# A change to a kernel

A Trainium2 kernel in raw Bass. Each change is traced through the code before it is run; then its result is given, and at the end why.

## The inputs

From the reference program:

~~~python
kernel_name = 'mk_xattn_ffn_d4_seqx_r8_1cff67'
~~~

The reference program's inputs, by name, type and shape:

~~~text
x: float32 [2, 256, 512]
ctx_4096: float32 [2, 512, 512]
mask_BxSxS2_ff0: float32 [2, 256, 512]
mask_SxS2_bk0: bool [256, 512]
L0_xattn_wq: float32 [512, 4096]
L0_xattn_wk: float32 [512, 1024]
L0_xattn_wv: float32 [512, 1024]
L0_xattn_wo: float32 [4096, 512]
L0_ffn_w12: float32 [1024, 512]
L0_ffn_b12: float32 [1024]
L0_ffn_w3: float32 [512, 512]
L0_ffn_b3: float32 [512]
L1_xattn_Wq: float32 [1536, 512]
L1_xattn_Wk: float32 [384, 512]
L1_xattn_Wv: float32 [384, 512]
L1_xattn_Wo: float32 [512, 1536]
L1_ffn_W_base: float32 [512, 512]
L1_ffn_b_base: float32 [512]
L1_ffn_W_router: float32 [8, 512]
L1_ffn_b_router: float32 [8]
L1_ffn_lora_A: float32 [8, 512, 16]
L1_ffn_lora_B: float32 [8, 16, 512]
L2_xattn_Wq: float32 [512, 4096]
L2_xattn_Wk: float32 [512, 512]
L2_xattn_Wv: float32 [512, 512]
L2_xattn_Wo: float32 [4096, 512]
L2_ffn_A: float32 [64, 16, 512]
L2_ffn_B: float32 [64, 512, 16]
L2_ffn_Wr: float32 [64, 512]
L3_xattn_w_q: float32 [512, 512]
L3_xattn_w_k: float32 [128, 512]
L3_xattn_w_v: float32 [128, 512]
L3_xattn_w_out: float32 [512, 512]
L3_ffn_W1: float32 [2048, 512]
L3_ffn_b1: float32 [2048]
L3_ffn_W2: float32 [512, 2048]
L3_ffn_b2: float32 [512]
~~~

## The kernel

This version passes the check below. Parts that the changes do not touch are left out, as marked.

~~~python
from contextlib import ExitStack
import numpy as np
import concourse.bass as bass
from concourse import mybir
ALU = mybir.AluOpType
ACT = mybir.ActivationFunctionType
AX = mybir.AxisListType
F32 = mybir.dt.float32
F32R = mybir.dt.float32r
BF16 = mybir.dt.bfloat16
F16 = mybir.dt.float16
U8 = mybir.dt.uint8
P = 128
B, SQ, SK, D = 2, 256, 512, 512
T = B * SQ
C = B * SK
DK = D // P
TT = T // P
HG = 4
# ... lines 20 to 22 left out
FFN_H = 2048
# ... lines 24 to 30 left out
        self.scale = float(hd) ** -0.5
        self.packed = hd == 96
        self.ahead = self_keys
        self.qt = 3 if self.packed else HG
# ... lines 35 to 38 left out
TILES = 2 * B * HG
UNITS = B * HG
P_SCALE, V_SCALE = 2.0 ** 15, 2.0 ** 14
V_LEAST = 1e-30
PIPE = TILES + 4
def program(nc, A, out):
    ctx = ExitStack()
    with ctx:
# ... lines 47 to 49 left out
        def at(name, shape, dt, kb):
            return nc.alloc_sbuf_tensor_at(name, shape, dt, offset=base + int(kb * KB))
        def sem(name):
            return ctx.enter_context(nc.semaphore(name))
# ... lines 54 to 57 left out
        W = {"q": [at("wq_hi", [P, 4, 512], F32R, 64), at("wq_lo", [P, 4, 512], F32R, 72)],
# ... lines 59 to 63 left out
        ident = at("ident", [P, P], F32, 116)
# ... lines 65 to 70 left out
        nmax = at("nmax", [P, TILES], F32, 116.8125)
        rsum = at("rsum", [P, TILES], F32, 116.875)
        rinv = at("rinv", [P, TILES], F32, 116.9375)
        R0 = 117.5
# ... lines 75 to 79 left out
        def attention_space(l):
# ... lines 81 to 88 left out
            s.q = [[take(f"q{i}_{n}", [P, HG, T], F32R) for n in ("hi", "lo")] for i in range(2)]
            s.k = [take("k_hi", [P, B, l.keys], F32R), take("k_lo", [P, B, l.keys], F32R)]
            s.v = take("v", [P, B, 2 * l.kt, l.hd], F16)
            s.pt = take("pt", [P, 3, 2, 2 * l.kt, P], F16)
            s.ab = take("ab", [P, 3, 2, l.keys], F16)
            s.vs = take("vs", [P, B, l.keys], F32)
            s.vab = take("vab", [P, B, 2, l.keys], F16)
            if l.rope:
                s.cos, s.sin = take("cos", [P, SK], F32), take("sin", [P, SK], F32)
                s.ra, s.rb = take("ra", [P, 2, 512], F32), take("rb", [P, 2, 512], F32)
                s.mask = take("mask", [P, TT, SK], F32)
# ... lines 100 to 111 stand in the diff
        l3o = at("l3_o", [P, 2, SQ], F32, R0 + 86)
        l3r = at("l3_r", [P, 2, SQ], F32, R0 + 88)
        vmax = at("v_max", [P, B, 2], F32, 117.03125)
        vlim = at("v_limit", [P, B], F32, 117.0625)
        vdiv = at("v_divisor", [P, B], F32, 117.09375)
        vrec = at("v_inverse", [P, 2, B], F32, 117.125)
        vout = at("v_out_scale", [P, 2, B], F32, 117.15625)
# ... lines 119 to 150 left out
        HT = FFN_H // P
        q_w2 = at("q_w2", [P, HT, D], BF16, 32)
        q_w1 = [at(f"q_w1_{i}", [P, 2, FFN_H], BF16, kb) for i, kb in enumerate((48, 96))]
# ... lines 154 to 158 left out
        q_b1 = at("q_b1", [P, HT], F32, 61.25)
# ... lines 160 to 174 left out
        w1_ints = nc.dram_tensor("first_weight_rounded", (P, DK, FFN_H), BF16, kind="Internal").ap()
        w2_ints = nc.dram_tensor("second_weight_rounded", (P, HT, D), BF16, kind="Internal").ap()
# ... lines 177 to 187 left out
        ps_s = ctx.enter_context(nc.psum_tensor("ps_s", [P, 4, 512], F32))
        ps_t = [ctx.enter_context(nc.psum_tensor(f"ps_t{i}", [P, 512], F32)) for i in range(3)]
        ps_o = ctx.enter_context(nc.psum_tensor("ps_o", [P, 512], F32))
        turn_banks = [ps_t[0], ps_t[1], ps_t[2], ps_o]
        ring = [ps_s[:, i, :] for i in range(4)]
# ... lines 193 to 195 left out
        s_lay = sem("layer_consts_in")
# ... lines 197 to 208 left out
        w_in = {r: sem(f"w_{r}_in") for r in ("q", "kv", "o", "f")}
        w_rdy = {r: sem(f"w_{r}_split") for r in ("q", "kv", "o", "f")}
# ... lines 211 to 213 left out
        s_link = sem("dve_chain")
# ... lines 215 to 244 left out
        s_wout = [sem("even_rounded_rows_stored"), sem("odd_rounded_rows_stored")]
        s_wback = [sem("first_weight_rounded_in"), sem("second_weight_rounded_in")]
        s_out = sem("stored")
# ... lines 248 to 252 left out
        START = {}
# ... lines 254 to 286 left out
        def load(sp, role, n, src, before, parts=P, cols=512, tiles=4):
            if before is not None:
                sp.wait_ge(w_rdy[before[0]], before[1] * 8)
            sp.dma_start(RAW[role][0:parts, 0:tiles, 0:cols], src).then_inc(w_in[role], 16)
# ... lines 291 to 301 left out
        def split(pool, role, n, used, piece, parts=P, cols=512, flat=False):
# ... lines 303 to 306 left out
            w, hi, lo = (a[:, :, :].rearrange("p a n -> p (a n)")[:, piece * cols:(piece + 1) * cols] if flat else
# ... lines 308 to 429 left out
        def hi_act(e, dst, src, g, scale=1.0):
            e.wait_ge(g_full, g + 1)
            e.activation(dst, src, ACT.Copy, scale=scale).then_inc(g_hi, 1)
        def lo_dve(e, dst, hi, src, hin, scale=1.0):
# ... lines 434 to 573 left out
        row_maxima, row_rounding = RowMaxima(), RowRounding()
        class Attention:
# ... lines 576 to 592 left out
                def job(name, g, slots):
                    kind, i = name[0].lower(), int(name[1])
                    j = Job(len(self.jobs), kind, g, i, name[0].isupper(), slots[-1])
                    self.jobs.append(j)
                    for part, k in enumerate(slots):
                        self.parts.setdefault(k, []).append((j, part))
                    self.ended.setdefault(j.end, []).append(j)
# ... lines 600 to 852 left out
            def bank(self, j):
                return (ring[3] if self.l.rope else ps_t[0][:, :], ps_t[2][:, :])[j.n % 2]
# ... lines 855 to 993 left out
                def attend(u):
                    b = u // HG % B
                    if u % HG == 0 and u // UNITS % l.kv_every == 0:
                        e.wait_ge(s_vT[b], 16 * (c.sets + u // UNITS // l.kv_every + 1))
                    for t in (2 * u, 2 * u + 1):
                        n = c.tile + t
                        e.wait_ge(s_pT[n % 3], 16 * (n // 3 + 1))
                    if u >= 1:
                        e.wait_ge(s_olo, c.unit + u)
                    o = ps_o[0:hd, 0:SQ].rearrange("p (t q) -> p t q", t=2)
                    for kk in range(l.kt):
                        mm = passes(e, o, [sp.v[:, b, part + kk, :] for part in (0, l.kt)],
                                    [sp.pt[:, u % 3, :, part + kk, :] for part in (0, l.kt)], kk == 0, kk == l.kt - 1)
                    mm.then_inc(s_pv, 1)
# ... lines 1008 to 1018 left out
            def act(self, e):
                l, c, sp = self.l, self.c, self.s
                hd = l.hd
                for k in self.slots:
# ... lines 1023 to 1044 left out
                    for kv, b in self.sets.get(k, ()):
# ... lines 1046 to 1048 left out
                        e.activation(sp.vab[0:hd, b, 0, :], sp.vs[0:hd, b, :], ACT.Copy,
                                     scale=vrec[0:hd, kv % 2, b:b + 1]).then_inc(s_va, 1)
                    if 0 <= k < self.N:
                        i = k % TILES
                        e.wait_ge(s_max, c.tile + k + 1)
                        e.activation(self.scores_out(k), self.scores_out(k), ACT.Exp, bias=nmax[:, i:i + 1],
                                     scale=-1.0 if l.rope else 1.0, accum_out=rsum[:, i:i + 1]).then_inc(s_exp, 1)
                    if self.rounding:
                        self.rounding.act_spread(e, k, self.row_piece_at, self.row_bank)
                    for j in self.ended.get(k - 2, ()):
                        if j.rope is not None:
                            e.wait_ge(s_ra, j.rope + 1)
                            e.activation(self.qk_tile(j, 0), sp.ra[:, j.rope % 2, :], ACT.Copy,
                                         scale=l.scale if j.kind == "q" else 1.0).then_inc(g_hi, 1)
                    u = self.unit_at(k)
                    if u is not None:
                        kv, b = u // UNITS // l.kv_every, u // HG % B
                        e.wait_ge(s_pv, c.unit + u + 1)
                        e.activation(self.o_planes(u, hd)[0], ps_o[0:hd, 0:SQ], ACT.Copy,
                                     scale=vout[0:hd, kv % 2, b:b + 1]).then_inc(s_ohi, 1)
            def dve(self, e, link):
                l, c, sp = self.l, self.c, self.s
                hd = l.hd
                def largest(k):
                    g, i = k // TILES, k % TILES
                    b, qt = i // (2 * HG), i % 2
# ... lines 1075 to 1081 left out
                def values_scale(j):
                    e.wait_ge(s_kept, c.kept + j.kept + 1)
                    e.tensor_reduce(vmax[0:hd, j.i, int(j.own):int(j.own) + 1], self.kept(j), AX.X, ALU.max,
                                    apply_absolute_value=True).then_inc(g_free, 1)
# ... lines 1086 to 1184 left out
        s_f0e, s_f0s, s_f0hi, s_f0lo = (sem(f"f0_{n}") for n in ("exp", "bias_negated", "hi", "lo"))
# ... lines 1186 to 1195 left out
        def f0_pool(e):
            e.wait_ge(w_in["o"], c0.o * 16 + 16)
            e.wait_ge(g_full, c0.g - 4)
            for j in range(4):
                w, hi, lo = (a[:, :, j * P:(j + 1) * P] for a in (raw_big, *W["o"]))
# ... lines 1201 to 1225 left out
        def f0_act(e):
            for j in range(4):
# ... lines 1228 to 1231 left out
                e.activation(f0_e[:, j % 2, :], ring_of(2 * j, c0), ACT.Exp, bias=f0_nb[:, j:j + 1],
                             scale=-1.0).then_inc(s_f0e, 1)
# ... lines 1234 to 1337 left out
        def f2_pe(e):
# ... lines 1339 to 1355 left out
            for half, (role, n) in enumerate((("f", 2), ("o", c2.o + 2))):
                e.wait_ge(w_rdy[role], 8 * n)
# ... lines 1358 to 1367 left out
        def f2_act(e):
            for t in range(TT):
                e.wait_ge(s_f2m, 1)
                e.activation(f2_g[:, t, :], f2_s[:, t, :], ACT.Exp, bias=f2_nm[:, t:t + 1]).then_inc(s_f2e, 1)
            for half in range(2):
                turn_act(e, c2.g + 9 + 4 * half, c2.hi + 4 * half, f2_h[half], banks_at(c2.g + 9 + 4 * half))
        def f2_dve(e, link):
            e.wait_ge(s_f2r, 1)
            e.tensor_copy(f2_tok[0:64, 0, 0, :], ps_t[0][0:64, :]).then_inc(s_f2c, 1)
# ... lines 1377 to 1400 left out
                                    ring_of(n, c2).rearrange("p (k r) -> p k r", r=16),
                                    f2_g[:, t, 32 * half:32 * half + 32].unsqueeze(2).to_broadcast([P, 32, 16]),
                                    ALU.mult).then_inc(g_free, 1)
            for half in range(2):
# ... lines 1405 to 1412 stand in the diff
                self.n, self.kind, self.blk, self.i, self.slots, self.end = n, kind, blk, i, slots, slots[-1]
                self.hi = None
            def bank(self):
                if self.n < 4 or self.n == 5:
                    return ring[self.n % 4 if self.n < 4 else 0]
                return ring[0] if self.n == L3_JOBS - 1 else ps_t[2][:, :]
        def l3_plan():
            jobs = []
# ... lines 1421 to 1427 stand in the diff
                job("q", 0, m, *([m - 7] * 4))
            in_quad("v", 1, 0, 0)
            in_quad("k", 1, 0, 1)
            for m in range(4):
                in_quad("q", 1, m, 3 + m)
            for blk in (2, 3):
                first = 8 * (blk - 1)
                in_quad("k", blk, 0, first)
                in_quad("o", blk - 2, 0, first + 2)
                in_quad("o", blk - 2, 1, first + 3)
                for m in range(4):
# ... lines 1439 to 1475 stand in the diff
            e.dma_start(raw_kv[:, :, 192:256], A["l3_wkv"][1][:, :, 128:192]).then_inc(w_in["kv"], 16)
            load(e, "q", c3.q, A["l3_wq"][0], ("o", c3.o))
            e.wait_ge(g_full, c2.g)
            e.dma_start(l3m8[:, :, :], A["l3_mask"]).then_inc(s_lay, 16)
            e.dma_start(l3sel[:, :], A["l3_sel"]).then_inc(s_lay, 16)
# ... lines 1481 to 1488 stand in the diff
                w = raw_kv[:, piece, 0:cols]
                hi, lo = W["kv"][0][:, piece, 0:cols], W["kv"][1][:, piece, 0:cols]
                e.tensor_tensor(hi, w, one[:, 0:1].to_broadcast([P, cols]), ALU.mult).then_inc(w_rdy["kv"], 1)
                e.wait_ge(w_rdy["kv"], 8 * (c3.kv + which) + 2 * piece + 1)
                e.tensor_tensor(lo, w, hi.bitcast(F32), ALU.subtract).then_inc(w_rdy["kv"], 1)
        def l3_pool_first(e):
            e.wait_ge(g_full, c2.g + 1)
# ... lines 1496 to 1502 stand in the diff
                    split_all(e, "o", c3.o, None)
                if k == 16:
                    e.wait_ge(s3["job_full"], find3["k", 1, 0].n + 1)
                    l3_split_kv(e, 1, 128)
                if k == 33:
                    e.wait_ge(s3["job_full"], find3["q", 1, 3].n + 1)
                if 33 <= k < 37:
                    split(e, "q", c3.q + 1, None, k - 33)
                if k == 82:
                    e.wait_ge(s3["job_full"], find3["o", 1, 1].n + 1)
                if 82 <= k < 86:
                    split(e, "o", c3.o + 1, None, k - 82)
                if k == 96:
                    e.wait_ge(s3["job_full"], find3["q", 3, 3].n + 1)
                if 96 <= k < 100:
                    split(e, "q", c3.q + 2, None, k - 96)
                if k % 8 == 1 and 0 <= k - 9 < N3:
                    u = (k - 9) // 8
# ... lines 1521 to 1535 stand in the diff
                    e.wait_ge(s3["scaled"], u + 1)
                    if blk >= 2:
                        e.wait_ge(s3["job_full"], find3["o", blk - 2, 1].n + 1)
                    e.tensor_tensor(hi, l3o[:, u % 2, :], one[:, 0:1].to_broadcast([P, SQ]), ALU.mult).then_inc(s3["ohi"], 1)
                    e.wait_ge(s3["ohi"], u + 1)
                    e.tensor_tensor(lo, l3o[:, u % 2, :], hi.bitcast(F32), ALU.subtract).then_inc(s3["olo"], 1)
                if k == 118:
                    norms[7].pool_half(e, 0)
# ... lines 1544 to 1549 stand in the diff
                    e.wait_ge(w_rdy["o"], 8 * (c3.o + j.blk // 2 + 1))
                e.wait_ge(s3["olo"], 4 * j.blk + part + 1)
                t = 2 * (j.blk % 2) + j.i
                mm = passes(e, o, planes(l3ot, slice(None), part, slice(t * P, (t + 1) * P)),
                            planes(W["o"], slice(None), part, slice(None)), part == 0, part == 3)
            elif j.kind == "q":
                b = j.blk % 2
                if part == 0:
                    e.wait_ge(w_rdy["q"], 8 * (c3.q + j.blk // 2 + 1))
# ... lines 1559 to 1562 left out
            else:
                b = j.blk % 2
                if part == 0:
                    e.wait_ge(w_rdy["kv"], 8 * (c3.kv + 1 + (j.kind == "k" and j.blk >= 2)))
                c = P if j.kind == "v" else 0
                mm = passes(e, o, planes(W["kv"], slice(None), part, slice(c, c + P)),
                            planes(cT, slice(None), part, slice(b * SK, (b + 1) * SK)), part == 0, part == DK - 1)
            if part == 3:
                mm.then_inc(s3["job_full"], 1)
        def l3_pe_first(e):
            for j in jobs3[0:2]:
                for part in range(4):
                    if part == 0:
                        last = c3.g - 8
# ... lines 1577 to 1612 stand in the diff
                if k % 4 == 0 and 0 <= k < N3:
# ... lines 1614 to 1643 stand in the diff
            def job_out(j):
                e.wait_ge(s3["job_full"], j.n + 1)
                if j.kind == "k":
                    if j.blk >= 2:
                        e.wait_ge(s3["S"], 32 * (j.blk - 1))
                    e.activation(l3y[j.blk % 2][0][:, :], j.bank(), ACT.Copy).then_inc(s3["job_hi"], 1)
                elif j.kind == "q":
                    if j.hi >= 2:
# ... lines 1652 to 1683 stand in the diff
                    c = k % TILES
# ... lines 1685 to 1692 stand in the diff
                    e.wait_ge(s3["job_hi"], j.hi + 1)
                    y = l3y[j.blk % 2]
                    e.tensor_tensor(y[1][:, :], j.bank(), y[0][:, :].bitcast(F32), ALU.subtract).then_inc(s3["job_out"], 1)
                elif j.kind == "q":
                    e.wait_ge(s3["job_hi"], j.hi + 1)
                    e.scalar_tensor_tensor(out=l3x[j.blk % 2][:, j.i, :], in0=j.bank()[:, 0:SQ], scalar=l3sel[:, 0:1],
                                           in1=l3t[:, j.hi % 2, :].bitcast(F32), op0=ALU.mult, op1=ALU.add)\
# ... lines 1700 to 1706 stand in the diff
                    if j.blk >= 2:
                        e.wait_ge(s3["job_out"], find3["o", j.blk - 2, j.i].n + 1)
                    e.tensor_tensor(x[:, t, :], j.bank(), x[:, t, :], ALU.add).then_inc(s3["job_out"], 1)
                    if j.blk >= 2 and t < TT - 1:
                        e.wait_ge(s3["job_out"], j.n + 1)
                        e.bn_stats(st[:, t, :], x[:, t, :])
            def largest(i):
# ... lines 1714 to 1722 stand in the diff
            e.tensor_scalar(l3selq[:, 0:1], l3sel[:, 1:2], 0.25, None, ALU.mult).then_inc(s3["sel"], 1)
            link(e.tensor_scalar(l3mask[:, :, :], l3m8[:, :, :], -1.0, -NEG, ALU.add, ALU.mult))
            job_out(jobs3[0])
            for k in slots3:
                if k == 122:
# ... lines 1728 to 1746 stand in the diff
                    e.wait_ge(s3["exp"], 8 * u + 8)
# ... lines 1748 to 1760 stand in the diff
                    e.wait_ge(s3["job_out"], find3["o", 2, 1].n + 1)
                    norms[7].dve_stats(e, link, 0)
            e.wait_ge(s3["job_out"], L3_JOBS)
        cf = START["f3"]
        s4 = {n: sem(f"f3_{n}") for n in ("x_mask", "x_kept",
                                         "out_full", "out_kept", "int_full", "int_out", "row_full", "row_out", "largest", "diag",
                                         "x_int", "summed", "masks", "h_scaled", "h_int", "h_int_dve", "kept_max", "magnitude", "x_magnitude", "hi", "lo", "used", "acc", "finished", "added", "dequantised", "outliers_added",
                                         "x_staged")}
        INT_BEHIND = {7: 0, 9: 1, 11: 2, 12: 3, 13: 4, 14: 5}
        EARLY = len(INT_BEHIND)
        DVE_TILES = (0, 3, 6, 9, 12, 15)
# ... lines 1772 to 1801 stand in the diff
                else:
                    e.wait_ge(s4["finished"], t + 1 - sum(p < t for p in POOL_OUT))
                e.dma_start(out[t // 2, t % 2 * P:(t % 2 + 1) * P, :], x[:, t, :]).then_inc(s_out, 16)
            e.wait_ge(s_out, 16 * TT)
        def f3_split(e, cc, piece):
            role = "qo"[cc % 2]
            n = (cf.q, cf.o)[cc % 2] + cc // 2
            if piece == 0:
                e.wait_ge(w_in[role], 16 * n + 16)
            w = raw_of(cc)[:, piece, :]
            hi, lo = W[role][0][:, piece, :], W[role][1][:, piece, :]
            e.tensor_tensor(hi, w, one[:, 0:1].to_broadcast([P, 512]), ALU.mult).then_inc(w_rdy[role], 1)
            e.wait_ge(w_rdy[role], 8 * n + 2 * piece + 1)
            e.tensor_tensor(lo, w, hi.bitcast(F32), ALU.subtract).then_inc(w_rdy[role], 1)
        def f3_pool(e):
            for cc in range(1, 8):
                if cc == 1:
                    e.wait_ge(s3["job_full"], L3_JOBS)
                elif cc < 6:
                    e.wait_ge(s4["out_full"], 4 * (cc - 1))
                else:
                    e.wait_ge(s4["used"], 4 * (cc - 5))
                for piece in range(4):
                    f3_split(e, cc, piece)
# ... lines 1826 to 1836 stand in the diff
                e.activation(xT[0][:, d, :], xF[:, d, :], ACT.Copy, scale=q_mo[:, d:d + 1]).then_inc(g_hi, 1)
            for d in range(DK):
                e.wait_ge(g_full, cf.g - 4 + d + 1)
                e.activation(xF[:, d, :], last_norm_banks[d], ACT.Copy).then_inc(s4["x_kept"], 1)
# ... lines 1841 to 1843 left out
        def f3_norm_dve(e, link):
            def lo(d):
                e.wait_ge(g_hi, START["ln7"].hi + d + 1)
                e.scalar_tensor_tensor(out=xT[1][:, d, :], in0=xF[:, d, :], scalar=q_mo[:, d:d + 1],
                                       in1=xT[0][:, d, :].bitcast(F32), op0=ALU.mult, op1=ALU.subtract).then_inc(g_free, 1)
# ... lines 1849 to 1856 left out
        def f3_pe(e):
# ... lines 1858 to 1861 left out
            def spread(o, scales):
# ... lines 1863 to 1865 left out
            def out_first(j):
                chunk, role = j // 4, "qo"[(j // 4) % 2]
                if j % 4 == 0:
                    e.wait_ge(w_rdy[role], 8 * ((cf.q, cf.o)[chunk % 2] + chunk // 2 + 1))
                if j >= 2:
                    e.wait_ge(s4["out_kept"], j - 1)
                for d in range(DK):
                    if j == 0:
                        e.wait_ge(g_free, cf.g - 3 + d)
# ... lines 1875 to 1877 left out
            def int_first(j):
                if j == 0:
                    e.wait_ge(s_wback[0], 32)
# ... lines 1881 to 1887 left out
            def out_second(hb):
                cc, role = 4 + hb // 4, "qo"[(hb // 4) % 2]
# ... lines 1890 to 2086 left out
        def _(e):
# ... lines 2088 to 2107 left out
        def _(e):
# ... lines 2109 to 2140 left out
        def _(e):
# ... lines 2142 to 2161 left out
        def _(e):
# ... lines 2163 to 2189 left out
        def _(e):
            links = [0]
            def link(ins):
                links[0] += 1
                ins.then_inc(s_link, 1)
                e.wait_ge(s_link, links[0])
# ... lines 2196 to 2257 left out
    a["l3_wq"] = groups(wq.T, 2)
# ... lines 2259 to 2262 left out
    lo = (np.arange(128) % 32 >= 16).astype(np.float32)
    a["l3_sel"] = np.stack([lo * np.float32(0.25), 1 - 2 * lo], 1).astype(np.float32)
    a["f3_w1"] = groups(i["L3_ffn_W1"].T, 4)
# ... lines 2266 to 2279 left out
    A = {k[3:]: nc.dram_tensor(k, v.shape, _mybir.dt.from_np(v.dtype), kind="ExternalInput").ap() for k, v in arrays.items()}
# ... lines 2281 to 2284 left out
~~~

## The check

Each version is built for the chip and then run in the instruction-level simulator with its race detector on. The run must end, and the outputs must be finite and agree with the reference within bounds. A version can fail by a data race, a semaphore race, a deadlock, NaN or inf, wrong values, a read of memory that it has not written, or a refusal by the build. The simulator fills memory that was never written with NaN and refuses most reads of bytes that still belong to an earlier tile.

## Change 1, to the kernel above

~~~diff
--- before.py
+++ after.py
@@ -100,12 +100,18 @@
             return s
         SP = {l.name: attention_space(l) for l in (L0, L1, L2)}
         l3x = [at(f"l3_x{i}", [P, 4, SQ], F32R, R0 + 4 * i) for i in range(2)]
-        l3pt = [[at(f"l3_pt{i}_{n}", [P, 4, SQ], F32R, R0 + 8 + 8 * i + 4 * j) for j, n in enumerate(("hi", "lo"))]
-                for i in range(2)]
-        l3p = at("l3_p", [P, 6, SK], F32, R0 + 24)
+        l3pt = [at(f"l3_pt{i}", [P, 2, 8, P], F16, R0 + 8 + 4 * i) for i in range(6)]
+        l3ab = [at(f"l3_ab{i}", [P, 2, SK], F16, R0 + kb) for i, kb in enumerate((66, 68, 70, 72, 32, 34))]
+        l3ones = at("l3_ones", [P, P], F32, R0 + 64)
+        l3diag = at("l3_diag", [P, P], F32, R0 + 64.5)
+        l3vmax = at("l3_vmax", [P, B], F32, R0 + 65)
+        l3vlim = at("l3_vlimit", [P, B], F32, R0 + 65.0625)
+        l3vdiv = at("l3_vdivisor", [P, B], F32, R0 + 65.125)
+        l3vrec = at("l3_vinverse", [P, B], F32, R0 + 65.1875)
+        l3vout = at("l3_vout_scale", [P, B], F32, R0 + 65.25)
         l3ot = [at(f"l3_ot_{n}", [P, 4, T], F32R, R0 + 36 + 8 * j) for j, n in enumerate(("hi", "lo"))]
         l3rb = at("l3_rb", [P, 2, 2, P], F32, R0 + 52)
-        l3v = [at(f"l3_v{i}", [P, 4, 640], F32R, R0 + 54 + 10 * i) for i in range(2)]
+        l3v = [at(f"l3_v{i}", [P, 4, 640], F16, R0 + 54 + 5 * i) for i in range(2)]
         l3mask = at("l3_mask", [P, 2, SK], F32, R0 + 74)
         l3y = [[at(f"l3_y{i}_{n}", [P, SK], F32R, R0 + 78 + 4 * i + 2 * j) for j, n in enumerate(("hi", "lo"))]
                for i in range(2)]
@@ -1405,8 +1411,10 @@
                 turn_dve(e, c2.g + 9 + 4 * half, c2.hi + 4 * half, f2_h[half], banks_at(c2.g + 9 + 4 * half))
             add_to_x(e, 17, c2, True)
         c3 = START["l3"]
-        s3 = {n: sem(f"l3_{n}") for n in ("S", "max", "exp", "rec", "T", "thi", "tlo", "pv", "spread", "scaled", "ohi", "olo", "zero", "sel",
+        s3 = {n: sem(f"l3_{n}") for n in ("S", "max", "exp", "first_part", "second_part", "rec", "aside", "aside_free", "vhi",
+                                         "vdiag", "vscale", "pv", "spread", "scaled", "ohi", "olo", "zero", "sel",
                                          "job_full", "job_hi", "job_out")}
+        s3_crossed = [sem(f"l3_probs_crossed_{i}") for i in range(6)]
         N3 = 4 * 32
         class Job3:
             def __init__(self, n, kind, blk, i, slots):
@@ -1421,7 +1429,7 @@
             def job(kind, blk, i, *slots):
                 jobs.append(Job3(len(jobs), kind, blk, i, slots))
             def in_quad(kind, blk, i, quad):
-                job(kind, blk, i, 4 * quad, 4 * quad, 4 * quad + 1, 4 * quad + 1)
+                job(kind, blk, i, 4 * quad + 2, 4 * quad + 2, 4 * quad + 3, 4 * quad + 3)
             job("k", 0, 0, *([-9] * 4))
             job("v", 0, 0, *([-8] * 4))
             for m in range(4):
@@ -1439,37 +1447,35 @@
                     in_quad("q", blk, m, first + 4 + m)
             in_quad("o", 2, 0, 26)
             in_quad("o", 2, 1, 28)
-            job("o", 3, 0, 128, 129, 130, 134)
-            job("o", 3, 1, 131, 132, 133, 134)
+            job("o", 3, 0, 128, 129, 130, 137)
+            job("o", 3, 1, 131, 132, 133, 137)
             for i, j in enumerate(j for j in jobs if j.kind in "kq"):
                 j.hi = i
             return jobs
         jobs3 = l3_plan()
         L3_JOBS = len(jobs3)
         find3 = {(j.kind, j.blk, j.i): j for j in jobs3}
-        slots3 = range(-7, 136)
+        slots3 = range(-7, 139)
         steps3, ended3 = {}, {}
         for j in jobs3:
             for part, k in enumerate(j.slots):
                 steps3.setdefault(k, []).append((j, part))
             ended3.setdefault(j.end, []).append(j)
-        pieces3, piece_at3, lo_count3 = [], {}, []
+        aside3, aside_bank = {}, ps_t[1]
         for k in slots3:
+            for at_k, piece in ((-5, ("max", 0)), (6, ("max", 1))):
+                if k == at_k:
+                    aside3[piece] = len(aside3)
             if k % 32 == 4 and 0 <= k < N3:
-                piece_at3["v", k // 32] = len(pieces3)
-                pieces3.append("v")
+                aside3["v", k // 32] = len(aside3)
             if k % 8 == 2 and 0 <= k - 10 < N3:
-                piece_at3["r", (k - 10) // 8] = len(pieces3)
-                pieces3.append("r")
-            if 0 <= k - 2 < N3:
-                piece_at3["t", k - 2] = len(pieces3)
-                pieces3.append("t")
-        for p in range(len(pieces3)):
-            lo_count3.append(sum(x != "r" for x in pieces3[:p + 1]))
+                aside3["r", (k - 10) // 8] = len(aside3)
         def l3_tile(i):
             return i // 32, i // 8 % 4, i // 4 % 2 * 2 + i % 2, i // 2 % 2
         def l3_unit(i):
             return i // 4 * 2 + i % 2
+        def l3_bank(i):
+            return (ring[0], ring[1], ring[2], ring[3], ps_t[0][:, :])[i % 5]
         def l3_sp(e):
             e.wait_ge(w_rdy["kv"], 8 * c3.kv)
             e.dma_start(raw_kv[:, :, 0:192], A["l3_wkv"][0]).then_inc(w_in["kv"], 16)
@@ -1481,8 +1487,20 @@
             e.wait_ge(w_rdy["kv"], 8 * (c3.kv + 1))
             e.dma_start(raw_kv[:, :, 0:128], A["l3_wkv"][1][:, :, 0:128]).then_inc(w_in["kv"], 16)
             load(e, "o", c3.o, A["l3_wo"][0], ("q", c3.q + 1))
-            load(e, "q", c3.q + 1, A["l3_wq"][1], ("o", c3.o + 1))
-            load(e, "o", c3.o + 1, A["l3_wo"][1], ("q", c3.q + 2))
+            for k in range(1, N3 + 1):
+                i = k - 1
+                u = l3_unit(i)
+                e.wait_ge(s3["second_part"], i + 1)
+                if u >= 6:
+                    e.wait_ge(s3["pv"], u - 5)
+                e.dma_start_transpose(l3pt[u % 6][:, l3_tile(i)[3], :, :], l3ab[i % 6][:, :, :].rearrange("p a n -> p (a n)"))\
+                    .then_inc(s3_crossed[i % 6], 16)
+                if k == 10:
+                    load(e, "q", c3.q + 1, A["l3_wq"][1], ("o", c3.o + 1))
+                if k == 40:
+                    load(e, "o", c3.o + 1, A["l3_wo"][1], ("q", c3.q + 2))
+                if k in F3_LOADS_AT:
+                    f3_sp_ahead(e, F3_LOADS_AT.index(k))
         def l3_split_kv(e, which, cols):
             e.wait_ge(w_in["kv"], 16 * c3.kv + (32 if which == 0 else 48))
             for piece in range(4):
@@ -1496,7 +1514,8 @@
             l3_split_kv(e, 0, 256)
             split_all(e, "q", c3.q, c2.g + 5)
             for par in range(2):
-                e.memset(l3v[par][:, :, :].rearrange("p t c -> p (t c)").bitcast(F32), 0.0).then_inc(s3["zero"], 1)
+                e.memset(l3v[par][:, :, :].rearrange("p t c -> p (t c)"), 0.0).then_inc(s3["zero"], 1)
+            e.memset(l3ones[:, :], 1.0).then_inc(s3["zero"], 1)
         def l3_pool(e):
             for k in slots3:
                 if k == 0:
@@ -1521,15 +1540,15 @@
                     c = u % 2 * 8
                     e.wait_ge(s3["rec"], u + 1)
                     if u >= 2:
-                        e.wait_ge(s3["T"], piece_at3["r", u - 2] + 1)
+                        e.wait_ge(s3["aside"], aside3["r", u - 2] + 1)
                     for qt in range(2):
                         last = e.tensor_tensor(l3rb[:, u % 2, qt, :].rearrange("p (a b r) -> p a b r", b=2, r=32),
                                                rinv[:, c:c + 8].rearrange("p (a t b) -> p t a b", t=2, b=2)[:, qt, :, :].unsqueeze(3)
                                                .to_broadcast([P, 2, 2, 32]),
                                                one[:, 0:1].unsqueeze(2).unsqueeze(3).to_broadcast([P, 2, 2, 32]), ALU.mult)
                     last.then_inc(s3["spread"], 1)
-                if k % 8 == 5 and 0 <= k - 13 < N3:
-                    u = (k - 13) // 8
+                if k % 8 == 0 and 0 <= k - 16 < N3:
+                    u = (k - 16) // 8
                     blk, m, _, _ = l3_tile(8 * u)
                     b = blk % 2
                     hi, lo = [a[:, m, b * SQ:(b + 1) * SQ] for a in l3ot]
@@ -1544,6 +1563,8 @@
         def l3_project(e, j, part):
             if part == 0 and j.n >= 4:
                 e.wait_ge(s3["job_out"], {4: 0, 5: 1, L3_JOBS - 1: j.n - 1}.get(j.n, j.n) or 1)
+            if part == 0 and j.n == L3_JOBS - 1:
+                e.wait_ge(s3["second_part"], N3)
             o = j.bank()
             if j.kind == "o":
                 if part == 0:
@@ -1577,36 +1598,36 @@
                         e.wait_ge(g_free, last + (j.n - last) % 4 + 1)
                     l3_project(e, j, part)
         def l3_pe(e):
-            def take_turn_bank(p):
-                if p >= 2:
-                    if pieces3[p - 2] == "r":
-                        e.wait_ge(s3["thi"], p - 1)
-                    else:
-                        e.wait_ge(s3["tlo"], lo_count3[p - 2])
-                return ps_t[p % 2]
+            def take_aside(p):
+                if p:
+                    e.wait_ge(s3["aside_free"], p)
+                return aside_bank
             def scores(quad, qt):
                 blk, m, g0, _ = l3_tile(4 * quad)
                 if qt == 0 and quad % 2 == 0:
                     e.wait_ge(s3["job_out"], max(6, find3["q", blk, m].n + 1))
-                if quad:
-                    e.wait_ge(s3["max"], 4 * quad - 2 + 2 * qt)
+                pair = 2 * quad + qt
+                if pair >= 2:
+                    e.wait_ge(s3["second_part"], 2 * pair - 3)
                 for gi in range(2):
                     r = slice(32 * (g0 + gi), 32 * (g0 + gi) + 32)
                     for y in range(2):
-                        mm = e.matmul(ring[2 * qt + gi], l3x[blk % 2][r, m, qt * P:(qt + 1) * P], l3y[blk % 2][y][r, :],
+                        mm = e.matmul(l3_bank(2 * pair + gi), l3x[blk % 2][r, m, qt * P:(qt + 1) * P], l3y[blk % 2][y][r, :],
                                       start=y == 0, stop=y == 1)
                         if y == 1:
                             mm.then_inc(s3["S"], 1)
             def attend(u):
                 blk, m, g, _ = l3_tile(u // 2 * 4 + u % 2)
                 if u % 16 == 0:
-                    e.wait_ge(s3["tlo"], lo_count3[piece_at3["v", blk]])
-                e.wait_ge(s3["tlo"], lo_count3[piece_at3["t", u // 2 * 4 + 2 + u % 2]])
+                    e.wait_ge(s3["aside_free"], aside3["v", blk] + 1)
+                for i in (u // 2 * 4 + u % 2, u // 2 * 4 + u % 2 + 2):
+                    e.wait_ge(s3_crossed[i % 6], 16 * (i // 6 + 1))
                 if g == 0 and u:
                     e.wait_ge(s3["scaled"], u // 4)
                 for k in range(4):
                     for y in range(2):
-                        mm = e.matmul(ps_o[:, 0:SQ], l3v[blk % 2][:, k, g * P:(g + 1) * P], l3pt[u % 2][y][:, k, :],
+                        mm = e.matmul(ps_o[:, 0:SQ].rearrange("p (t q) -> p t q", t=2), l3v[blk % 2][:, k, g * P:(g + 1) * P],
+                                      l3pt[u % 6][:, :, 4 * y + k, :],
                                       start=g == 0 and k == 0 and y == 0, stop=g == 3 and k == 3 and y == 1)
                 mm.then_inc(s3["pv"], 1)
             for k in slots3:
@@ -1614,30 +1635,28 @@
                     scores(k // 4, 1)
                 if k % 32 == 4 and 0 <= k < N3:
                     blk = k // 32
-                    o = take_turn_bank(piece_at3["v", blk])
+                    o = take_aside(aside3["v", blk])
                     r = slice(64 * (blk // 2), 64 * (blk // 2) + 64)
                     e.wait_ge(s3["job_out"], find3["v", blk % 2, 0].n + 1)
                     for t in range(4):
                         mm = e.transpose(o[:, t * 64:(t + 1) * 64], l3vs[r, blk % 2, t * P:(t + 1) * P], ident[r, r])
-                    mm.then_inc(s3["T"], 1)
+                    mm.then_inc(s3["aside"], 1)
+                if k in (-5, 6):
+                    b = int(k == 6)
+                    o = take_aside(aside3["max", b])
+                    e.wait_ge(s3["vdiag"], b + 1)
+                    e.matmul(o[:, 0:P], l3ones[:, :], l3diag[:, :], start=True, stop=True).then_inc(s3["aside"], 1)
                 if k % 8 == 2 and 0 <= k - 10 < N3:
                     u = (k - 10) // 8
-                    o = take_turn_bank(piece_at3["r", u])
+                    o = take_aside(aside3["r", u])
                     e.wait_ge(s3["spread"], u + 1)
                     for qt in range(2):
                         mm = e.transpose(o[:, qt * P:(qt + 1) * P], l3rb[:, u % 2, qt, :], ident[:, :])
-                    mm.then_inc(s3["T"], 1)
-                if k % 4 >= 2 and 0 <= k - 6 < N3:
-                    attend((k - 6) // 4 * 2 + k % 2)
+                    mm.then_inc(s3["aside"], 1)
+                if k % 4 in (1, 2) and 0 <= k - 9 < N3:
+                    attend((k - 9) // 4 * 2 + (k - 1) % 4)
                 for j, part in steps3.get(k, ()):
                     l3_project(e, j, part)
-                if 0 <= k - 2 < N3:
-                    i = k - 2
-                    o = take_turn_bank(piece_at3["t", i])
-                    e.wait_ge(s3["exp"], i + 1)
-                    for kk in range(4):
-                        mm = e.transpose(o[:, kk * P:(kk + 1) * P], l3p[:, i % 6, kk * P:(kk + 1) * P], ident[:, :])
-                    mm.then_inc(s3["T"], 1)
                 if k % 4 == 1 and 0 <= k + 3 < N3:
                     scores((k + 3) // 4, 0)
         def l3_act(e):
@@ -1652,32 +1671,24 @@
                         e.wait_ge(s3["job_out"], jobs3[j.n - 2].n + 1)
                     e.activation(l3t[:, j.hi % 2, :], j.bank()[:, 0:SQ], ACT.Copy, scale=l3selq[:, 0:1]).then_inc(s3["job_hi"], 1)
             e.wait_ge(s3["sel"], 1)
-            e.wait_ge(s3["zero"], 2)
+            e.wait_ge(s3["zero"], 3)
             job_out(jobs3[0])
             for k in slots3:
                 if k % 32 == 5 and 0 <= k < N3:
                     blk = k // 32
-                    p = piece_at3["v", blk]
-                    e.wait_ge(s3["T"], p + 1)
+                    e.wait_ge(s3["aside"], aside3["v", blk] + 1)
+                    e.wait_ge(s3["vscale"], blk % 2 + 1)
                     if blk >= 2:
                         e.wait_ge(s3["pv"], 16 * (blk - 1))
                     e.activation(l3v[blk % 2][:, :, :].rearrange("p t (g c) -> p t g c", c=160)[:, :, :, 0:16],
-                                 ps_t[p % 2][:, 0:256].rearrange("p (t g d) -> p t g d", t=4, d=16), ACT.Copy).then_inc(s3["thi"], 1)
+                                 aside_bank[:, 0:256].rearrange("p (t g d) -> p t g d", t=4, d=16), ACT.Copy,
+                                 scale=l3vrec[:, blk % 2:blk % 2 + 1]).then_inc(s3["vhi"], 1)
                 if k % 8 == 3 and 0 <= k - 11 < N3:
                     u = (k - 11) // 8
-                    p = piece_at3["r", u]
-                    e.wait_ge(s3["T"], p + 1)
+                    e.wait_ge(s3["aside"], aside3["r", u] + 1)
                     if u >= 2:
                         e.wait_ge(s3["scaled"], u - 1)
-                    e.activation(l3r[:, u % 2, :], ps_t[p % 2][:, 0:SQ], ACT.Copy).then_inc(s3["thi"], 1)
-                if 0 <= k - 3 < N3:
-                    i = k - 3
-                    p, u, qt = piece_at3["t", i], l3_unit(i), l3_tile(i)[3]
-                    e.wait_ge(s3["T"], p + 1)
-                    if u >= 2:
-                        e.wait_ge(s3["pv"], u - 1)
-                    e.activation(l3pt[u % 2][0][:, :, qt * P:(qt + 1) * P],
-                                 ps_t[p % 2][:, :].rearrange("p (k q) -> p k q", q=P), ACT.Copy).then_inc(s3["thi"], 1)
+                    e.activation(l3r[:, u % 2, :], aside_bank[:, 0:SQ], ACT.Copy).then_inc(s3["aside_free"], 1)
                 for j in ended3.get(k - 1, ()):
                     job_out(j)
                 if 0 <= k < N3:
@@ -1685,8 +1696,12 @@
                     e.wait_ge(s3["max"], k + 1)
                     if k >= TILES:
                         e.wait_ge(s3["rec"], k // 8 - 1)
-                    e.activation(l3p[:, k % 6, :], l3p[:, k % 6, :], ACT.Exp, bias=nmax[:, c:c + 1], scale=-1.0,
-                                 accum_out=rsum[:, c:c + 1]).then_inc(s3["exp"], 1)
+                    o = l3_bank(k)
+                    e.activation(o, o, ACT.Exp, bias=nmax[:, c:c + 1], scale=-1.0, accum_out=rsum[:, c:c + 1]).then_inc(s3["exp"], 1)
+                    if k >= 6:
+                        e.wait_ge(s3_crossed[k % 6], 16 * (k // 6))
+                    e.wait_ge(s3["exp"], k + 1)
+                    e.activation(l3ab[k % 6][:, 0, :], o, ACT.Copy, scale=P_SCALE).then_inc(s3["first_part"], 1)
         def l3_dve(e, link):
             def job_out(j):
                 if j.kind == "k":
@@ -1700,7 +1715,12 @@
                         .then_inc(s3["job_out"], 1)
                 elif j.kind == "v":
                     e.wait_ge(s3["job_full"], j.n + 1)
+                    at = slice(j.blk, j.blk + 1)
+                    link(e.tensor_reduce(l3vmax[:, at], j.bank(), AX.X, ALU.max, apply_absolute_value=True))
                     e.tensor_copy(l3vs[:, j.blk, :], j.bank()).then_inc(s3["job_out"], 1)
+                    if j.blk:
+                        e.wait_ge(s3["aside"], aside3["max", 0] + 1)
+                    e.tensor_scalar(l3diag[:, :], ident[:, :], l3vmax[:, at], None, ALU.mult).then_inc(s3["vdiag"], 1)
                 else:
                     t = 2 * (j.blk % 2) + j.i
                     e.wait_ge(s3["job_full"], j.n + 1)
@@ -1714,9 +1734,8 @@
                 _, _, _, qt = l3_tile(i)
                 c = i % TILES
                 e.wait_ge(s3["S"], i + 1)
-                if i >= 6:
-                    e.wait_ge(s3["T"], piece_at3["t", i - 6] + 1)
-                e.tensor_tensor_reduce(out=l3p[:, i % 6, :], in0=ring[i % 4], in1=l3mask[:, qt, :],
+                o = l3_bank(i)
+                e.tensor_tensor_reduce(out=o, in0=o, in1=l3mask[:, qt, :],
                                        scale=-1.0, scalar=F32_MAX, op0=ALU.add, op1=ALU.min,
                                        accum_out=nmax[:, c:c + 1]).then_inc(s3["max"], 1)
             e.wait_ge(s_lay, LAY["l3"])
@@ -1728,19 +1747,28 @@
                     norms[7].dve_scale(e, 0)
                 if 0 <= k < N3:
                     largest(k)
+                if 0 <= k - 1 < N3:
+                    i = k - 1
+                    a, b = (l3ab[i % 6][:, part, :] for part in (0, 1))
+                    e.wait_ge(s3["first_part"], i + 1)
+                    e.scalar_tensor_tensor(out=b, in0=l3_bank(i), scalar=P_SCALE, in1=a, op0=ALU.mult, op1=ALU.subtract)\
+                        .then_inc(s3["second_part"], 1)
+                if k in (-4, 7):
+                    at = slice(int(k == 7), int(k == 7) + 1)
+                    e.wait_ge(s3["aside"], aside3["max", at.start] + 1)
+                    e.tensor_reduce(l3vlim[:, at], aside_bank[:, 0:P], AX.X, ALU.max).then_inc(s3["aside_free"], 1)
+                    e.wait_ge(s3["aside_free"], aside3["max", at.start] + 1)
+                    link(e.tensor_scalar(l3vlim[:, at], l3vlim[:, at], V_LEAST, None, ALU.max))
+                    e.tensor_scalar(l3vout[:, at], l3vlim[:, at], 1.0 / (P_SCALE * V_SCALE), None, ALU.mult)
+                    link(e.tensor_scalar(l3vdiv[:, at], l3vlim[:, at], 1.0 / V_SCALE, None, ALU.mult))
+                    e.reciprocal(l3vrec[:, at], l3vdiv[:, at]).then_inc(s3["vscale"], 1)
                 if k % 32 == 5 and 0 <= k < N3:
-                    p = piece_at3["v", k // 32]
-                    v = l3v[k // 32 % 2][:, :, :].rearrange("p t (g c) -> p t g c", c=160)
-                    e.wait_ge(s3["thi"], p + 1)
-                    e.tensor_tensor(v[:, :, :, 16:32], ps_t[p % 2][:, 0:256].rearrange("p (t g d) -> p t g d", t=4, d=16),
-                                    v[:, :, :, 0:16].bitcast(F32), ALU.subtract).then_inc(s3["tlo"], 1)
-                if 0 <= k - 3 < N3:
-                    i = k - 3
-                    p, qt = piece_at3["t", i], l3_tile(i)[3]
-                    pt = [a[:, :, qt * P:(qt + 1) * P] for a in l3pt[l3_unit(i) % 2]]
-                    e.wait_ge(s3["thi"], p + 1)
-                    e.tensor_tensor(pt[1], ps_t[p % 2][:, :].rearrange("p (k q) -> p k q", q=P), pt[0].bitcast(F32),
-                                    ALU.subtract).then_inc(s3["tlo"], 1)
+                    blk = k // 32
+                    v = l3v[blk % 2][:, :, :].rearrange("p t (g c) -> p t g c", c=160)
+                    e.wait_ge(s3["vhi"], blk + 1)
+                    e.scalar_tensor_tensor(out=v[:, :, :, 16:32], in0=aside_bank[:, 0:256].rearrange("p (t g d) -> p t g d", t=4, d=16),
+                                           scalar=l3vrec[:, blk % 2:blk % 2 + 1], in1=v[:, :, :, 0:16],
+                                           op0=ALU.mult, op1=ALU.subtract).then_inc(s3["aside_free"], 1)
                 if k % 8 == 0 and 0 <= k - 8 < N3:
                     u = (k - 8) // 8
                     c = u % 2 * 8
@@ -1748,13 +1776,15 @@
                     if u >= 2:
                         e.wait_ge(s3["spread"], u - 1)
                     e.reciprocal(rinv[:, c:c + 8], rsum[:, c:c + 8]).then_inc(s3["rec"], 1)
-                if k % 8 == 4 and 0 <= k - 12 < N3:
-                    u = (k - 12) // 8
+                if k % 8 == 7 and 0 <= k - 15 < N3:
+                    u = (k - 15) // 8
+                    b = l3_tile(8 * u)[0] % 2
                     e.wait_ge(s3["pv"], 4 * u + 4)
-                    e.wait_ge(s3["thi"], piece_at3["r", u] + 1)
+                    e.wait_ge(s3["aside_free"], aside3["r", u] + 1)
                     if u >= 2:
                         e.wait_ge(s3["olo"], u - 1)
-                    e.tensor_tensor(l3o[:, u % 2, :], ps_o[:, 0:SQ], l3r[:, u % 2, :], ALU.mult).then_inc(s3["scaled"], 1)
+                    e.scalar_tensor_tensor(out=l3o[:, u % 2, :], in0=ps_o[:, 0:SQ], scalar=l3vout[:, b:b + 1], in1=l3r[:, u % 2, :],
+                                           op0=ALU.mult, op1=ALU.mult).then_inc(s3["scaled"], 1)
                 for j in ended3.get(k - 1, ()):
                     job_out(j)
                 if k == 117:
@@ -1772,30 +1802,35 @@
         POOL_OUT = (0, 2)
         def raw_of(cc):
             return RAW["f"] if cc >= 2 and cc % 2 == 0 else RAW["o"]
+        F3_LOADS_AT = (72, 88, 102)
+        def f3_load_chunk(e, cc):
+            src = A["f3_w1"][cc] if cc < 4 else A["f3_w2"][cc - 4]
+            e.dma_start(raw_of(cc)[:, :, :], src).then_inc(w_in["qo"[cc % 2]], 16)
+        def f3_sp_ahead(e, step):
+            if step == 0:
+                e.wait_ge(s3["job_full"], find3["k", 3, 0].n + 1)
+                e.dma_start(q_b1[:, :], A["f3_b1"]).then_inc(s_lay, 16)
+                for stored in s_wout:
+                    e.wait_ge(stored, 8 * row_rounding.pieces)
+                for i in range(2):
+                    e.dma_start(q_w1[i][:, :, :], w1_ints[:, 2 * i:2 * i + 2, :]).then_inc(s_wback[0], 16)
+            elif step == 1:
+                e.wait_ge(w_rdy["o"], 8 * cf.o)
+                f3_load_chunk(e, 0)
+                e.dma_start(q_w2[:, :, :], w2_ints).then_inc(s_wback[1], 16)
+            else:
+                e.wait_ge(w_rdy["q"], 8 * (cf.q + 1))
+                f3_load_chunk(e, 1)
         def f3_sp(e):
-            def load_chunk(cc):
-                src = A["f3_w1"][cc] if cc < 4 else A["f3_w2"][cc - 4]
-                e.dma_start(raw_of(cc)[:, :, :], src).then_inc(w_in["qo"[cc % 2]], 16)
-            e.wait_ge(s3["job_full"], find3["k", 3, 0].n + 1)
-            e.dma_start(q_b1[:, :], A["f3_b1"]).then_inc(s_lay, 16)
-            for stored in s_wout:
-                e.wait_ge(stored, 8 * row_rounding.pieces)
-            for i in range(2):
-                e.dma_start(q_w1[i][:, :, :], w1_ints[:, 2 * i:2 * i + 2, :]).then_inc(s_wback[0], 16)
-            e.wait_ge(w_rdy["o"], 8 * cf.o)
-            load_chunk(0)
-            e.dma_start(q_w2[:, :, :], w2_ints).then_inc(s_wback[1], 16)
-            e.wait_ge(w_rdy["q"], 8 * (cf.q + 1))
-            load_chunk(1)
             e.wait_ge(g_full, cf.g)
-            load_chunk(2)
+            f3_load_chunk(e, 2)
             e.dma_start(q_b2[:, :], A["f3_b2"]).then_inc(s_lay, 16)
             e.wait_ge(w_rdy["o"], 8 * (cf.o + 1))
-            load_chunk(3)
+            f3_load_chunk(e, 3)
             for cc in range(4, 8):
                 role = "qo"[cc % 2]
                 e.wait_ge(w_rdy[role], 8 * ((cf.q, cf.o)[cc % 2] + cc // 2))
-                load_chunk(cc)
+                f3_load_chunk(e, cc)
             for t in range(TT):
                 if t in POOL_OUT:
                     e.wait_ge(s4["added"], POOL_OUT.index(t) + 1)
@@ -1826,11 +1861,10 @@
             for i, t in enumerate(POOL_OUT):
                 e.wait_ge(s4["dequantised"], i + 1)
                 e.tensor_tensor(x[:, t, :], x[:, t, :], q_c[:, t, :], ALU.add).then_inc(s4["added"], 1)
-        out_bank = [ps_t[1 - piece_at3["t", N3 - 1] % 2][:, :], ps_t[piece_at3["t", N3 - 1] % 2][:, :]]
+        out_bank = [ps_t[0][:, :], ps_t[1][:, :]]
         int_bank = [ps_t[2][:, :], ps_o[:, :]]
         acc_i = [ps_t[0][:, :], ps_t[1][:, :], ps_t[2][:, :], ps_o[:, :]]
-        last_turn = piece_at3["t", N3 - 1] % 2
-        last_norm_banks = [ring[1], ring[2], ring[3], ps_t[last_turn][:, :]]
+        last_norm_banks = [ring[1], ring[2], ring[3], ps_t[1][:, :]]
         def f3_norm_act(e):
             def hi(d):
                 e.wait_ge(s4["x_mask"], 2 * d + 2)
~~~

### Trace

1. The diff, hunk by hunk.
 - Allocations: six `l3pt` (F16, R0+8..32), six `l3ab` (2 KiB each at R0+66..74 and R0+32..36), `l3ones`, `l3diag` and five small `[P, B]` tensors in R0+64..66, and `l3v` now F16 at R0+54..64.
 - Semaphores: `T`, `thi`, `tlo` go; `first_part`, `second_part`, `aside`, `aside_free`, `vhi`, `vdiag`, `vscale` and six `s3_crossed` come.
 - Plan: `in_quad` slots move by 2, last `o` parts go to 137, `slots3` ends at 138. `aside3` replaces `pieces3`; `l3_bank(i)` cycles over five banks.
 - SP: 128 transposing DMAs, with the f3 loads at k = 72, 88, 102.
 - Pool: F16 memsets, ones memset, third `zero`; the olo work moves to k%8==0.
 - PE: scores wait on `second_part`; a ones-by-diag matmul is added; attends move to k-9; probability transposes go.
 - ACT and DVE: mask and exp in place in PSUM, two F16 parts of P, V scaled.
 - f3: `out_bank` and `last_norm_banks` are fixed at ps_t[0] and ps_t[1].

2. Addresses. `l3pt` is 2·8·128·2 = 4096 B, so six fill 8..32. `l3ab[4]` and `[5]` fill 32..36, and `l3ot` starts at 36. `l3v` is 4·640·2 = 5120 B, giving 54..59 and 59..64. The ones take 64..64.5, the diagonal 64.5..65, the small tensors end below 65.5, and `l3ab[0..3]` fill 66..74 up to `l3mask`. No overlap; the old layout covered the same span.

3. Does PE at k=-5 read `l3ones` before Pool has written it? PE waits only `vdiag` ≥ 1. DVE raises that after `job_out(jobs3[0])`, which waits `job_hi` ≥ 1. ACT raises `job_hi` only after `e.wait_ge(s3["zero"], 3)`. Pool raises exactly 3. The chain is complete; the same chain puts the earlier DVE and ACT users of ps_t[1] ahead of this matmul. Closed.

4. `aside3` order: max0=0 (k=-5), v0=1 (4), max1=2 (6), r0=3 (10), r1=4 (18), r2=5, r3=6 (34), v1=7 (36), r15 at k=130. PE takes p after `aside_free` ≥ p. Frees: DVE at -4 (1), DVE at 5 (2), DVE at 7 (3), ACT at 11 (4). Can increments from DVE and ACT be confused? Each use starts only after PE has met the previous count, and the freeing engine waits `aside` ≥ p+1, for v through ACT's `vhi`. They are serial. `l3diag` is rewritten at DVE k=4 after `aside` ≥ 1.

5. Score banks. Pair n writes tiles 2n and 2n+1, whose banks last held 2n-5 and 2n-4. The wait `2 * pair - 3` covers tiles 0..2n-4. Pair 2: wait 1, tile 5 takes ring[0] from tile 0. Pair 63: wait 123, tiles 126 and 127 follow 121 and 122. Tile 4 is the first user of ps_t[0], later than the chain of step 3.
 Cycle? scores(q,0) in slot 4q-3 needs tile 4q-4, finished in DVE slot 4q-3, whose `largest(4q-3)` needs S from an earlier quad. scores(q,1) in slot 4q needs DVE slot 4q-1. No cycle.

6. Within a bank: PE, `S`, DVE mask in place, `max`, ACT exp in place, own wait on `exp`, ACT copy, `first_part`, DVE second part, `second_part`, PE. Every hand-over is by completion, so no collision of the kind the Trainium skill's PSUM page describes. The DVE operations have one PSUM tensor input each, and PSUM writes are F32. `nmax` reuse after 16 tiles is covered since `largest(i)` follows second_part(i-2).

7. `l3ab[k%6]`: ACT waits `s3_crossed[k % 6]` ≥ 16·(k//6). At k=6 that is 16, at k=127 slot 1 needs 336, and tiles 1,7,...,121 give 21·16 = 336. DVE's half follows `first_part`. One semaphore per buffer, with at most one DMA in flight on it: DMA i+6 needs second_part(i+6), which follows ACT's wait. This is what the Trainium skill's DMA page asks. All l3 transposes issue from SP, so there is one transposing stream.

8. `l3pt[u%6]`: SP waits `pv` ≥ u-5. Tile 12 is unit 6 and waits 1, attend(0) at PE slot 9. That attend needs `crossed[0]` and `crossed[2]`, tiles 0 and 2. No cycle: ACT slot k needs DMA k-6, which needs an attend near slot k-9.
 Attends: k=9→0, 10→1, 13→2, 14→3, 133→62, 134→63. All 64 are present. Chunks 0..3 are the high part and 4..7 the low, matched by `4 * y + k`; the `[P,2,128]` moving operand matches the rearranged output.

9. Late slots. Scaled u runs in DVE slot 15+8u and needs `pv` 4u+4 from PE slot 14+8u; attend(4u+4) in slot 17+8u waits it. Pool olo in 16+8u. o(0,0) at slots 42, 43 needs olo 4 from Pool slot 40. For u=15: DVE 135, Pool 136, PE part 3 at 137, DVE job_out at 138. `range(-7, 139)` reaches it.
 The last job in ring[0] waits `second_part` 128; tile 125 was there. Closed.

10. SP stalls. k=10 waits Pool's o split, listed early. k=40 waits q pieces from Pool slots 33..36, which need `scaled` 3 (DVE 31) and `rec` 4 (DVE 32), while tile 39 is already sent. k=88 waits Pool 82..85. k=102 waits Pool 96..99, whose w_in comes from SP at 88. No cycle. `s_wout` producers are left out; their stores belong to earlier phases by name.

11. Numbers. The matmul spreads `l3vmax` over partitions and the reduce gives one limit per batch, so |V|·2^14/limit ≤ 2^14, and P·2^15 ≤ 32768; both fit F16. `l3vout` divides by 2^29 and multiplies by the limit. V's columns at 160g land in rows 32g of the 128-wide slice. The V high and low parts stay in separate rows as before, both multiplied with both P parts.
 Is `l3vout` read stale? It is read at slot 15 on DVE, long after the link and reciprocal with `vscale`, which ACT and then `vhi` pass back at slot 5. The Trainium skill's Vector page warns of a same-engine read after write; here a linked operation sits between, and its wait covers the write. `l3vlim` in place is preceded by a wait on `aside_free`. `l3vmax` is linked before use.

12. f3 banks. ps_t[1] was last read by ACT for r15. `scaled` 16 waits `aside_free`, olo 16 follows, and PE part 3 waits it before any norm transpose. ring[1..3] and ps_t[0] are released by `second_part` 128. `out_bank[1]` equals `last_norm_banks[3]` as before, so the relations of the omitted f3 waits hold.

13. Semaphores grow by 10. Many creations are left out, so the total cannot be formed. Uses of removed names on omitted lines cannot be seen either.

14. Weighing: no fault found. The riskiest new access is the transposing DMA into `l3pt[u % 6]`; `e.wait_ge(s3["pv"], u - 5)` closes its reuse, and the per-buffer `s3_crossed` closes the reads. Remaining risk lies in the semaphore total and omitted lines. The forecast is a pass.

Verdict before the run: it passes the check (chance of passing: 86 in 100).

### Result

The version failed with a data race.

~~~text
RaceCondition: Single-core race (core 0)
READ(st_64) without proper synchronization with prior op WRITE(st_64) which is DVE instruction #2788, but this READ is only synchronized with DVE instructions through #2787.
Prior Instruction I-24976 : DVE BNStats wait:S[l3_job_out]>=28 out=[dt.float32@st_64_set+6:[[24, 128], [1, 6]]] in=[dt.float32@x_49_set+512:[[2048, 128], [1, 512]]] 
Current Instruction I-24983 : DVE BNStatsAggregate out=[dt.float32@mv_65_set+2:[[8, 128], [1, 2]]] in=[dt.float32@st_64_set+6:[[24, 128], [1, 6]]]  update:S[dve_chain]++1
~~~

## Trying a fix

DVE instruction #2788 is the BNStats that writes `st` at +6, tile t=1, after its wait for `l3_job_out` ≥ 28. The reading BNStatsAggregate is known to follow DVE only through #2787. Job `o`(2,1) has n=27. `in_quad` now puts it in slots 114 and 115, so DVE runs `job_out` at the end of slot 116 instead of 114. At k=117 `norms[7].dve_stats` waits for `job_out` 28, but the residual add, likely #2787, raised that before `e.bn_stats`, which raises nothing. Between them come only `largest(117)` and the second part of tile 116; its `first_part` ≥ 117 rests on `largest(116)`, also before the BNStats. The `+ 2` shift in `in_quad` set this off. A repair must supply a waited completion of the BNStats itself. `link` at the producer does so for every tile and moves no slot; tile 2's statistics already precede the counted add of job 29.

~~~diff
--- before.py
+++ after.py
@@ -1730,5 +1730,5 @@
                     if j.blk >= 2 and t < TT - 1:
                         e.wait_ge(s3["job_out"], j.n + 1)
-                        e.bn_stats(st[:, t, :], x[:, t, :])
+                        link(e.bn_stats(st[:, t, :], x[:, t, :]))
             def largest(i):
                 _, _, _, qt = l3_tile(i)
~~~

DVE now waits for each BNStats before its next instruction, so the aggregate at k=117 sees `st` ordered. `link` is the argument of `l3_dve` and is already used in the `v` branch of `job_out`. Three more increments enter `s_link`, counted by `links[0]`; the wait is on DVE's own finished work, so no cycle arises. The remaining risk is a fault hidden behind this one, in the omitted f3 or norm lines. A pass is more likely than not. Chance of passing: 74 in 100.

The patched version passed the check.

The run confirms that `link` on the `bn_stats` closes the reported race; the patched version was not run on a chip. It is a cure, since DVE waits for the statistics' own completion. The try asked for a waited completion of the BNStats itself, which is stricter than the rule: a waited completion of any later DVE compute instruction before the aggregate, such as `largest(117)`, would also have ordered it. For tiles 0 and 2 the wait is more order than the code needs. All of change 1 stays. That #2787 is the add was inferred, and `dve_stats` itself is left out.

## Why change 1 failed

A wait on a compute instruction's count covers that instruction and the compute before it on that engine, not the one issued next.

In the passing kernel `bn_stats` ran in slot 114. DVE's `thi` wait in slot 116 followed ACT's exp of tile 115, hence `largest(115)`, hence the statistics.

The Trainium skill's Vector page warns that a same-engine read after write is unsafe, but measured that one intervening DVE operation removes the stale read. `largest(117)` and the second-part operation intervene, so likely only the checker objects; not run on a chip.

The trace in hindsight. No step visited the LayerNorm statistics. Step 1 recorded "`in_quad` slots move by 2", but step 9 followed only the producers and waits of the `o` jobs. It never asked what consumes `("o", 2, 1)` at the fixed slot `if k == 117:`. The body of `dve_stats` is left out, but the printed lines were enough to raise the question: `bn_stats` carries no `then_inc`, and the wait in front of `dve_stats` is already met by the add.

Step 11 applied the same-engine read-after-write warning only to `l3vout`, `l3vlim` and `l3vmax`, and step 14's "no fault found" rested on that narrow use. The printed recounts of steps 4, 5, 7 and 9 agree with the code, as does the growth by ten semaphores of step 13. They do not touch this fault.

To carry over. When a change shifts job slots in a software-pipelined kernel, list the consumers pinned to fixed slots. For each producer without an increment, name the later wait whose chain starts after it, since a wait on an earlier instruction's count does not cover it.
